# A change to a kernel

A Trainium2 kernel in Tile for eight cores. Each change is traced through the code before it is run; then its result is given, and at the end why.

## The inputs

From the reference program:

~~~python
kernel_name = 'mk_adj_resnorm_d2_adj_r2_045291'
_drawn_inputs = setup_float32
def setup_float32(seed: int=0):
    np.random.seed(seed)
    _w = jnp.asarray
    def _rec_inputs():
        import jax
        import jax.numpy as jnp
        _gk = jax.random.key(0)
        x = -8.776e-05 + 1 * jax.random.normal(jax.random.fold_in(_gk, 1), (10000, 128), jnp.float32)
        _a = jax.random.bernoulli(jax.random.fold_in(_gk, 2), 0.0002, (10000, 10000))
        _a = jnp.logical_or(_a, jnp.eye(10000, dtype=bool))
        _af = _a.astype(jnp.float32)
        _af = _af * jax.random.uniform(jax.random.fold_in(_gk, 3), (10000, 10000), jnp.float32, 0.05, 1)
        adj = _af
        return (x, adj)
    x, adj = _rec_inputs()
    def _L0_gnn_setup():
        import jax, jax.numpy as jnp
        import numpy as np
        N_USER = 10000
        N_ITEM = 10000
        HID = 128
        key = jax.random.key(0)
        k1, k2, k3, k4, k5, k6, k7 = jax.random.split(key, 7)
        scale = 1.0 / np.sqrt(HID)
        return {'user_feat': jax.random.normal(k1, (N_USER, HID), dtype=jnp.float32), 'item_feat': jax.random.normal(k2, (N_ITEM, HID), dtype=jnp.float32), 'adj': jax.random.uniform(k3, (N_USER, N_ITEM), dtype=jnp.float32), 'W_item': jax.random.uniform(k4, (HID, HID), dtype=jnp.float32, minval=-scale, maxval=scale), 'b_item': jax.random.uniform(k5, (HID,), dtype=jnp.float32, minval=-scale, maxval=scale), 'W_user': jax.random.uniform(k6, (HID, HID), dtype=jnp.float32, minval=-scale, maxval=scale), 'b_user': jax.random.uniform(k7, (HID,), dtype=jnp.float32, minval=-scale, maxval=scale)}
    _L0_gnn_all = _L0_gnn_setup()
    _L0_gnn_in = {k: v for k, v in _L0_gnn_all.items() if k in ('item_feat', 'W_item', 'b_item', 'W_user', 'b_user')}
    del _L0_gnn_all
    def _L1_gnn_setup():
        import jax, jax.numpy as jnp
        import numpy as np
        N = 4096
        F_IN = 128
        F_OUT = 128
        key = jax.random.key(0)
        k1, k2, k3 = jax.random.split(key, 3)
        H = jax.random.normal(k1, (N, F_IN), dtype=jnp.float32)
        A_tilde = jax.random.uniform(k2, (N, N), dtype=jnp.float32)
        limit = np.sqrt(6.0 / (F_IN + F_OUT)).astype(np.float32)
        W = jax.random.uniform(k3, (F_IN, F_OUT), dtype=jnp.float32, minval=-limit, maxval=limit)
        return {'H': H, 'A_tilde': A_tilde, 'W': W}
    _L1_gnn_all = _L1_gnn_setup()
    _L1_gnn_in = {k: v for k, v in _L1_gnn_all.items() if k in ('W',)}
    del _L1_gnn_all
    return {'x': x, 'adj': adj, 'L0_gnn_item_feat': _L0_gnn_in['item_feat'], 'L0_gnn_W_item': _L0_gnn_in['W_item'], 'L0_gnn_b_item': _L0_gnn_in['b_item'], 'L0_gnn_W_user': _L0_gnn_in['W_user'], 'L0_gnn_b_user': _L0_gnn_in['b_user'], 'L1_gnn_W': _L1_gnn_in['W']}
def setup_float32(seed=0):
    import zlib
    import numpy as np
    out = dict(_drawn_inputs(seed))
    spreads = {}
    factors = {}
    for name, (base, spread) in spreads.items():
        noise = np.random.default_rng([zlib.crc32(name.encode()), seed]).standard_normal(out[name].shape)
        drawn = base * np.exp(spread * noise) if base else spread * noise
        out[name] = jnp.asarray(drawn.astype(out[name].dtype))
    for name, factor in factors.items():
        out[name] = (out[name] * factor).astype(out[name].dtype)
    return out
def setup_inputs():
    return {k: jnp.asarray(v).astype(jnp.bfloat16) for k, v in setup_float32(0).items()}
~~~

## The kernel

This version passes the check below.

~~~python
import heapq
import concourse.bass as bass
from concourse import mybir
from concourse.masks import make_identity
BF, F32, U32 = mybir.dt.bfloat16, mybir.dt.float32, mybir.dt.uint32
ACTF = mybir.ActivationFunctionType
ALU = mybir.AluOpType
NT = 10
SLOTS = 42
DEPTH = 3
GROUPS = [list(range(8))]
def input_shard_spec():
    rows = (("core_a", "core_b", "hbm"), None)
    return {"x": rows, "adj": rows}
ORDER = (9, 0, 1, 2, 3, 4, 5, 6, 7, 8)
RELOAD = ((9, 5), (0, 5))
TILES = ORDER + tuple(t for t, _ in RELOAD)
HALVED = (1, 2, 3)
def _plan(slots=SLOTS, t0=8.7, f_end=16.9, a1=24.7, dt=7.75, mm=0.0664, y_lag=7.2, dvt=0.605):
    mms = lambda p: 8 if p < 9 else 7
    seq = [(i, p, h) for i in range(NT) for h in ((1, 2) if i in HALVED else (0,)) for p in range(10)]
    for i, (t, first) in enumerate(RELOAD):
        seq += [(NT + i, p, 0) for p in ORDER[first:]]
    dropped = {(t, p) for t, first in RELOAD for p in ORDER[first:]}
    nload = NT + len(RELOAD)
    arr = [t0, a1, a1 + dt + 1.0] + [None] * (nload - 3)
    clock = {"pe": 0.0, "dve": 0.0}
    tdone, have, l1end, y = {}, {}, [None] * NT, [None] * NT
    nfree, freed = slots, []
    ti = 0
    l1 = [0, 0]
    tr_at, w_at, chain = {}, {}, {}
    done2, order = set(), []
    while len(done2) < 100:
        eng = "pe" if clock["pe"] <= clock["dve"] else "dve"
        now = clock[eng]
        cands = []
        if eng == "dve":
            for t, (k, at) in chain.items():
                cands.append((at, 0, ("c", t, k)))
            if ti < len(seq):
                i, p, h = seq[ti]
                if arr[i] is not None and (h == 2 or nfree > 0 or freed):
                    at = arr[i] - (dt / 2 if h == 1 else 0)
                    if h != 2 and nfree == 0:
                        at = max(at, freed[0])
                    cands.append((at, 1, ("T", i, p, h)))
        else:
            for t, at in tr_at.items():
                cands.append((at, 0, ("tr", t)))
            for t, at in w_at.items():
                cands.append((at, 0, ("w", t)))
            i, p = l1
            t = ORDER[i] if i < NT else None
            if (t, p) in tdone:
                f = 0 if i else t0 + (f_end - t0) * (p + 1) / 10 + 2.2
                cands.append((max(f, tdone[t, p]), 1, ("l1", t, p)))
            best = None
            for t in ORDER:
                if l1end[t] is None:
                    continue
                for p in ORDER:
                    if (t, p) not in done2 and y[p] is not None and (t, p) in have:
                        k = (max(y[p], have[t, p], now), 2, ("l2", t, p))
                        if best is None or k[0] < best[0]:
                            best = k
            if best:
                cands.append(best)
        live = [c for c in cands if c[0] <= now + 1e-6]
        if not live:
            other = clock["dve" if eng == "pe" else "pe"]
            clock[eng] = min([c[0] for c in cands] + [max(other, now) + 0.05])
            continue
        _, _, op = min(live, key=lambda c: (c[1], c[0]))
        order.append(op)
        kind, t = op[0], op[1]
        if kind == "T":
            i, p, h = op[1:]
            t = TILES[i]
            if h != 2:
                if nfree > 0:
                    nfree -= 1
                else:
                    heapq.heappop(freed)
            clock[eng] = now + (0.34 if h else 0.74 if t == 9 else dvt)
            if h != 1:
                tdone[t, p] = have[t, p] = clock[eng] + 0.1
                if p == 9 and i + 3 < nload:
                    arr[i + 3] = max(arr[i + 2] + dt + 0.73, clock[eng] + 1.8 + dt)
            ti += 1
        elif kind == "c":
            if op[2] == 0:
                clock[eng] = now + (0.73 if t in ORDER[:3] else 1.05)
                chain[t] = (1, clock[eng] + 0.65)
            else:
                del chain[t]
                clock[eng] = now + 0.53
                y[t] = now + 0.53 + y_lag + (0.6 if t == ORDER[0] else 0)
        elif kind == "tr":
            del tr_at[t]
            if t not in ORDER[:3]:
                clock["dve"] = max(clock["dve"], now) + 0.26
            clock[eng] = now + 0.07
            w_at[t] = now + 0.5
        elif kind == "w":
            del w_at[t]
            clock[eng] = now + 0.27
            chain[t] = (0, now + 0.27 + 0.35)
        elif kind == "l1":
            clock[eng] = now + mms(op[2]) * mm
            if op[1:] in dropped:
                del have[op[1:]]
                heapq.heappush(freed, clock[eng] + 0.2)
            l1[1] += 1
            if op[2] == 9:
                l1[:] = [l1[0] + 1, 0]
                l1end[t] = clock[eng]
                tr_at[t] = clock[eng] + 0.45
        else:
            clock[eng] = now + mms(op[2]) * mm
            done2.add(op[1:])
            heapq.heappush(freed, clock[eng] + 0.2)
    cutoff = next(i for i, op in enumerate(order) if op[0] == "l2" and op[2] == ORDER[-1])
    rest = [op for op in order[cutoff:] if op[0] == "l2"]
    assert len(rest) == len(order) - cutoff
    rem = {}
    for op in rest:
        rem.setdefault(op[1], []).append(op)
    tiles, mixed = sorted(rem, key=lambda t: (len(rem[t]), t)), []
    if NT - 1 in tiles[-3:]:
        tiles.remove(NT - 1)
        tiles.insert(NT - 4, NT - 1)
    for k, t in enumerate(tiles):
        due = round((k + 1) * (len(rest) - 4) / len(tiles))
        while len(mixed) + len(rem[t]) < due:
            fillers = [u for u in tiles[k + 1:] if len(rem[u]) > 1]
            if not fillers:
                break
            busy = (k - 1) % 3 if k and mixed[-1][1] == tiles[k - 1] else -1
            filler = max(fillers, key=lambda u: (tiles.index(u) % 3 != busy, len(rem[u])))
            mixed.append(rem[filler].pop(0))
        mixed += rem[t]
    return order[:cutoff] + mixed
def _kts(p):
    if p < 9:
        return [(2 * h + cc, par, 4 * h + 2 * cc + par, 38 * h + 4 * p + 2 * cc + par)
                for h in range(2) for cc in range(2) for par in range(2)]
    return [(0, 0, 0, 36), (0, 1, 1, 37), (1, 0, 2, 74), (1, 1, 3, 75), (2, 0, 4, 76), (2, 1, 5, 77)]
def kernel(tc, ins, outs):
    nc = tc.nc
    x, adj, feat = ins["x"], ins["adj"], ins["L0_gnn_item_feat"]
    out = outs[0]
    order = _plan()
    with (
        tc.sbuf_pool(name="const", bufs=1) as cp,
        tc.sbuf_pool(name="raw", bufs=3) as rp,
        tc.sbuf_pool(name="pieces", bufs=SLOTS) as pp,
        tc.sbuf_pool(name="small", bufs=3) as sp,
        tc.psum_pool(name="acc2", bufs=1) as ps2,
        tc.psum_pool(name="acc1", bufs=2) as ps1,
        tc.psum_pool(name="epi", bufs=1) as pse,
        tc.psum_pool(name="epo", bufs=2) as pso,
    ):
        ident = cp.tile([128, 128], BF, name="ident")
        make_identity(nc, ident[:])
        zero = cp.tile([128, 512], BF, name="zero")
        nc.vector.memset(zero[:], 0.0)
        eps = cp.tile([128, 1], F32, name="eps")
        nc.vector.memset(eps[:], 1e-5)
        warm = cp.tile([128, 1], F32, name="warm")
        nc.scalar.activation(out=warm[:], in_=eps[:], func=ACTF.Sqrt)
        one_row = cp.tile([1, 128], BF, name="one_row")
        nc.vector.memset(one_row[:], 1.0)
        b_rows = cp.tile([1, 2, 128], BF, name="b_rows")
        biases = cp.tile([128, 2, 128], BF, name="biases")
        wi_n = cp.tile([128, 128], BF, name="wi_n")
        wu_n = cp.tile([128, 128], BF, name="wu_n")
        w1 = cp.tile([128, 128], BF, name="w1")
        xs = cp.tile([128, NT, 128], BF, name="xs")
        def load_params():
            g = nc.gpsimd
            g.memset(fleft[:], 0.0)
            g.memset(xs[96:128, 9, :], 0.0)
            for dst, src in short_x_parts():
                g.dma_start(out=dst, in_=src)
            g.dma_start(out=fleft[0::8, 0:128],
                        in_=bass.AP(feat, 1248 * 128, [[1250 * 128, 8], [128, 2], [1, 128]]))
            g.dma_start(out=fleft[0::8, 128:129], in_=ones16[:])
            g.memset(feats[:, :, 128:129], 1.0)
            nc.scalar.dma_start(out=b_rows[:, 0, :], in_=bass.AP(ins["L0_gnn_b_item"], 0, [[0, 1], [1, 128]]))
            nc.scalar.dma_start(out=b_rows[:, 1, :], in_=bass.AP(ins["L0_gnn_b_user"], 0, [[0, 1], [1, 128]]))
            nc.scalar.dma_start(out=wi_n[:], in_=ins["L0_gnn_W_item"][:, :])
            nc.scalar.dma_start(out=wu_n[:], in_=ins["L0_gnn_W_user"][:, :])
        def x_parts(lo, hi):
            for s in range(8):
                h, q = divmod(s, 4)
                yield (xs[16 * s:16 * s + 16, lo:hi, :],
                       bass.AP(x, (38 * h + 4 * lo + q) * 128, [[76 * 128, 16], [4 * 128, hi - lo], [1, 128]]))
        def short_x_parts():
            for s in range(6):
                row, step = (38 * (s // 2) + 36 + s % 2, 76) if s < 4 else (1216 + s - 4, 2)
                yield xs[16 * s:16 * s + 16, 9, :], bass.AP(x, row * 128, [[step * 128, 16], [1, 128]])
            yield xs[96:98, 9, :], x[1248:1250, :]
        feats = cp.tile([128, 78, 129], BF, name="feats")
        fleft = cp.tile([128, 129], BF, name="fleft")
        yt = [cp.tile([128, 8 if t < 9 else 6, 128], BF, name=f"yt{t}") for t in range(NT)]
        yleft = cp.tile([128, 128], BF, name="yleft")
        nc.gpsimd.memset(yleft[:], 0.0)
        ones16 = cp.tile([16, 1], BF, name="ones16")
        nc.vector.memset(ones16[:], 1.0)
        def after(op, gate):
            tc.add_manual_dep(op.ins, gate.ins.name,
                              mybir.DependencyInfo(mybir.DependencyClass.Sync, mybir.DependencyReason.DATA),
                              reason="placed by hand")
        bulk, held = [], {}
        def bulk_load(out, in_):
            d = nc.sync.dma_start(out=out, in_=in_)
            size = out.shape[0] * out.shape[1]
            ahead = size
            for prev, n in reversed(bulk):
                ahead += n
                if ahead > DEPTH * 128 * 2500:
                    after(d, prev)
                    held["by"] = prev
                    break
            bulk.append((d, size))
            return d
        def late_parts():
            yield from x_parts(1, 9)
            yield w1[:], ins["L1_gnn_W"][:, :]
        gates, late = {}, late_parts()
        def load(i):
            t = TILES[i]
            raw = rp.tile([128, 4, 2500], BF, name="raw")
            for q in range(4):
                if t < 9 or q < 2:
                    row, step = 4 * t + q, 38
                elif q == 2:
                    row, step = 1216, 1
                else:
                    nc.vector.memset(raw[:, 3, :].bitcast(U32), 0)
                    for a in range(4):
                        nc.gpsimd.dma_start(out=raw[32 * a:32 * a + 2, 3, :],
                                          in_=bass.AP(adj, 1248 * 10000 + 2500 * a, [[10000, 2], [1, 2500]]))
                    continue
                src = bass.AP(adj, row * 10000, [[2500, 4], [step * 10000, 32], [1, 2500]])
                gates[i, q] = bulk_load(raw[:, q, :], src)
                if i >= 1:
                    part = next(late, None)
                    if part is not None:
                        d = nc.sync.dma_start(out=part[0], in_=part[1])
                        if "by" in held:
                            after(d, held["by"])
            return raw
        def load_feats():
            st = rp.tile([128, 78, 128], BF, name="raw")
            later = []
            for n, (lo, hi) in enumerate(((0, 8), (38, 46), (8, 16), (46, 54), (16, 24), (54, 62),
                                          (24, 32), (62, 70), (32, 38), (70, 76))):
                src = bass.AP(feat, lo * 128, [[1250 * 128, 8], [76 * 128, 16], [1, (hi - lo) * 128]])
                bulk_load(st[:, lo:hi, :].rearrange("p s k -> p (s k)"), src)
                if n < 6:
                    nc.scalar.copy(out=feats[:, lo:hi, 0:128], in_=st[:, lo:hi, :])
                else:
                    later.append((lo, hi))
            src = bass.AP(feat, 1216 * 128, [[1250 * 128, 8], [2 * 128, 16], [1, 2 * 128]])
            nc.sync.dma_start(out=st[:, 76:78, :].rearrange("p s k -> p (s k)"), in_=src)
            later.append((76, 78))
            return [(feats[:, lo:hi, 0:128], st[:, lo:hi, :]) for lo, hi in later]
        pieces, lefts = {}, {}
        def transposes(t, p, raw, part):
            rw = raw[:].rearrange("p q n -> p (q n)").bitcast(U32)
            rq = rw.rearrange("p (qh x) -> p qh x", qh=8)
            body = rq[:, :, 0:608].rearrange("p qh (d hc cc) -> p hc cc qh d", d=16, hc=2)
            def put(dst, c, n, src):
                o = dst[:].rearrange("p c m two -> p (c m two)").bitcast(U32).rearrange("p (c m) -> p c m", m=128)[:, c:c + n]
                if t < 9:
                    lo, hi = ((0, 4), (0, 2), (2, 4))[part]
                    nc.vector.transpose(out=o.rearrange("p c (hb q d) -> p c q d hb", hb=2, q=4)[:, :, lo:hi],
                                        in_=src(2 * lo, 2 * hi))
                else:
                    nc.vector.transpose(out=o[:, :, 0:64].rearrange("p c (hb q d) -> p c q d hb", hb=2, q=2), in_=src(0, 4))
                    nc.vector.transpose(out=o[:, :, 64:96].rearrange("p c (hb d) -> p c d hb", hb=2), in_=src(4, 6))
                    nc.vector.transpose(out=o[:, :, 96:128], in_=src(6, 8))
            if part != 2:
                pieces[t, p] = pp.tile([128, 4, 128, 2], BF, name="pc")
            pc = pieces[t, p]
            if p < 9:
                put(pc, 0, 4, lambda a, b: body[:, :, 2 * p:2 * p + 2, a:b])
                return
            put(pc, 0, 2, lambda a, b: body[:, :, 18, a:b])
            put(pc, 2, 1, lambda a, b: rq[:, a:b, 608:624])
            if part != 1:
                lsrc = raw[:].rearrange("p q (h x) -> p (q h) x", h=2)[:, :, 1248:1250].unsqueeze(3).broadcast_to([128, 8, 2, 8])
                ldst = pc[:, 3, 0:64, :].rearrange("p a b -> p (a b)")
                if t < 9:
                    nc.vector.transpose(out=ldst.rearrange("p (hb q d) -> p q d hb", hb=2, q=4), in_=lsrc)
                else:
                    nc.vector.transpose(out=ldst[:, 0:64].rearrange("p (hb q d) -> p q d hb", hb=2, q=2), in_=lsrc[:, 0:4])
                    nc.vector.transpose(out=ldst[:, 64:96].rearrange("p (hb d) -> p d hb", hb=2), in_=lsrc[:, 4:6])
                    nc.vector.transpose(out=ldst[:, 96:128], in_=lsrc[:, 6:8])
        finish = {}
        for op in order:
            if op[0] == "l2":
                finish.pop(op[1], None)
                finish[op[1]] = True
        place = {t: divmod(k, 3)[::-1] for k, t in enumerate(finish)}
        def acc2_of(t, n=128):
            bank, col = place[t]
            return acc2[bank][:, 128 * col:128 * col + n]
        acc2 = [ps2.tile([128, 512], F32, name=f"acc2_{b}") for b in range(3)]
        x1d = cp.tile([128, NT, 128], F32, name="x1d")
        deg = cp.tile([128, NT, 2], F32, name="deg")
        uts = cp.tile([128, 7, 128], BF, name="uts")
        w3 = cp.tile([128, 3, 128], BF, name="w3")
        acc1, zt, xts, os_, chains = {}, {}, {}, {}, {}
        with tc.collective(replica_groups=GROUPS, shared_outs=[y[:] for y in yt] + [yleft[:]], sems=11) as cc:
            def mm1(t, p):
                if p == 0:
                    acc1[t] = ps1.tile([128, 129], F32, name="acc1")
                kts = _kts(p)
                for n, (c, par, _, f) in enumerate(kts):
                    nc.tensor.matmul(acc1[t][:], lhsT=pieces[t, p][:, c, :, par], rhs=feats[:, f, :],
                                     start=(p == 0 and n == 0), stop=False)
                if p == 9:
                    left = pieces[t, 9][:, 3, 0:64, :].rearrange("p a b -> p (a b)")
                    nc.tensor.matmul(acc1[t][:], lhsT=left, rhs=fleft[:], start=False, stop=True)
            def epi1_transpose(t):
                a = acc1[t]
                zb = sp.tile([128, 128], BF, name="zb")
                nc.scalar.copy(out=zb[:], in_=a[:, 0:128])
                rs = deg[:, t, 0:1]
                nc.scalar.copy(out=rs, in_=a[:, 128:129])
                bb = sp.tile([128, 128], BF if t in xts else F32, name="bb" if t in xts else "ubb")
                if t in xts:
                    nc.scalar.activation(out=bb[:], in_=biases[:, 0, :], func=ACTF.Copy, scale=rs)
                else:
                    nc.vector.scalar_tensor_tensor(out=bb[:], in0=biases[:, 0, :], scalar=rs, in1=uts[:, t - 2, :],
                                                   op0=ALU.mult, op1=ALU.add)
                ztp = pse.tile([128, 128], BF, name="ztp")
                nc.tensor.transpose(ztp[:], zb[:], ident[:])
                z = sp.tile([128, 128], BF, name="zt")
                nc.scalar.copy(out=z[:], in_=ztp[:])
                nc.scalar.activation(out=deg[:, t, 1:2], in_=rs, func=ACTF.Copy, scale=1e-5)
                zt[t] = (z, bb)
            def epi1_user(t):
                xtp = pse.tile([128, 128], BF, name="ztp")
                nc.tensor.transpose(xtp[:], xs[:, t, :], ident[:])
                xt = sp.tile([128, 128], BF, name="xt")
                nc.scalar.copy(out=xt[:], in_=xtp[:])
                xts[t] = xt[:]
            def users():
                tp = pse.tile([128, 7, 128], BF, name="ztp")
                for k in range(7):
                    nc.tensor.transpose(tp[:, k, :], xs[:, k + 2, :], ident[:])
                yield
                xt = cp.tile([128, 7, 128], BF, name="xt8")
                nc.scalar.copy(out=xt[:], in_=tp[:])
                yield
                os8 = [pso.tile([128, 4, 128], F32, name="o") for _ in range(2)]
                for k in range(7):
                    o = os8[k // 4][:, k % 4]
                    nc.tensor.matmul(o, lhsT=ident[:], rhs=biases[:, 1, :], start=True, stop=False)
                    nc.tensor.matmul(o, lhsT=xt[:, k, :], rhs=w3[:, 1, :], start=False, stop=True)
                yield
                for k in range(2):
                    nc.scalar.copy(out=uts[:, 4 * k:4 * k + 4 - k], in_=os8[k][:, 0:4 - k])
                yield
            def epi1_rest(t):
                z, bb = zt[t]
                n = 128 if t < 9 else 98
                o = pso.tile([128, 128], F32, name="o")
                if t in xts:
                    nc.tensor.matmul(o[:], lhsT=ident[:], rhs=biases[:, 1, :], start=True, stop=False)
                    nc.tensor.matmul(o[:], lhsT=xts[t], rhs=w3[:, 1, :], start=False, stop=False)
                    nc.tensor.matmul(o[:], lhsT=ident[:], rhs=bb[:], start=False, stop=False)
                nc.tensor.matmul(o[:], lhsT=z[:], rhs=w3[:, 0, :], start=t not in xts, stop=True)
                os_[t] = (o, n)
            def chain(t):
                o, n = os_[t]
                if t not in xts:
                    h = sp.tile([128, 128], F32, name="h")
                    nc.vector.tensor_tensor(out=h[:n], in0=o[:n], in1=zt[t][1][:n], op=ALU.add)
                    o = h
                v = sp.tile([128, 128], F32, name="v")
                nc.vector.scalar_tensor_tensor(out=v[:n], in0=o[:n], scalar=0.0, in1=xs[:n, t, :], op0=ALU.max, op1=ALU.add)
                st = sp.tile([128, nc.vector.BN_STATS_DIM], F32, name="st")
                nc.vector.bn_stats(out=st[:n], in_=v[:n])
                mv = sp.tile([128, nc.vector.BN_AGGR_DIM], F32, name="mv")
                nc.vector.bn_aggr(out=mv[:n], in_=st[:n])
                sd = sp.tile([128, 1], F32, name="sd")
                nc.scalar.activation(out=sd[:n], in_=mv[:n, 1:2], func=ACTF.Sqrt, scale=deg[:n, t, 0:1], bias=deg[:n, t, 1:2])
                yield
                r2 = sp.tile([128, 2], F32, name="r2")
                nc.vector.reciprocal(out=r2[:n, 0:1], in_=sd[:n])
                yb = cp.tile([128, 128], BF, name="send", bufs=4)
                nc.vector.tensor_scalar(out=yb[:n], in0=v[:n], scalar1=mv[:n, 0:1], scalar2=r2[:n, 0:1],
                                        op0=ALU.subtract, op1=ALU.mult)
                nc.vector.tensor_tensor(out=r2[:n, 1:2], in0=r2[:n, 0:1], in1=deg[:n, t, 0:1], op=ALU.mult)
                ns = 8 if t < 9 else 6
                inc = cc.remote_dma_broadcast_einops(
                    yt[t][:], yb[0:16 * ns], remote_sem=cc.sems[t],
                    repeat="R (s d) k -> S (R d) s k", sizes=dict(s=ns, d=16))
                cc.wait_inc(cc.sems[t], inc, acquire=[yt[t][:]])
                if t == 9:
                    inc = cc.remote_dma_broadcast_einops(
                        yleft[0::8], yb[96:98], remote_sem=cc.sems[10], repeat="R p k -> S (R p) k")
                    cc.wait_inc(cc.sems[10], inc, acquire=[yleft[:]])
                nc.gpsimd.tensor_scalar(out=x1d[:n, t, :], in0=v[:n], scalar1=mv[:n, 0:1], scalar2=r2[:n, 1:2],
                                        op0=ALU.subtract, op1=ALU.mult)
                yield
            def mm2(t, p):
                n = 128 if t < 9 else 98
                a = acc2_of(t, n)
                for c, par, ys, _ in _kts(p):
                    nc.tensor.matmul(a, lhsT=yt[p][:, ys, :], rhs=pieces[t, p][:, c, 0:n, par],
                                     start=False, stop=False, skip_group_check=True)
                if p == 9:
                    left = pieces[t, 9][:, 3, 0:64, :].rearrange("p a b -> p (a b)")
                    nc.tensor.matmul(a, lhsT=yleft[:], rhs=left[:, 0:n], start=False, stop=True, skip_group_check=True)
            def warm_up(n, gate=None):
                for i in range(n):
                    m = nc.tensor.matmul(acc2[i % 3][:], lhsT=zero[:, 0:128], rhs=zero[:], start=False, stop=False, skip_group_check=True)
                    if gate is not None and i == 0:
                        after(m, gate)
            def w_transposes():
                tp = pse.tile([128, 3, 128], BF, name="ztp")
                for i, src in enumerate((wi_n[:], wu_n[:], xs[:, ORDER[0], :])):
                    nc.tensor.transpose(tp[:, i, :], src, ident[:])
                nc.vector.tensor_copy(out=w3[:], in_=tp[:])
                for i in range(2):
                    o = pso.tile([128, 128], F32, name="o")
                    nc.tensor.matmul(o[:], lhsT=one_row[:], rhs=b_rows[:, i, :], start=True, stop=True)
                    nc.vector.tensor_copy(out=biases[:, i, :], in_=o[:])
                xts[ORDER[0]] = w3[:, 2, :]
            raws = {}
            def transpose_op(i, p, part):
                transposes(TILES[i], p, raws[i], part)
                if p == 9 and part != 1 and i + 3 < NT + len(RELOAD):
                    raws[i + 3] = load(i + 3)
            left2 = {t: 10 for t in range(NT)}
            us = users()
            last_send = max(i for i, op in enumerate(order) if op[0] == "c")
            with tc.manual_schedule(engines={mybir.EngineType.PE, mybir.EngineType.DVE, mybir.EngineType.SP}):
                raws[0] = load(0)
                load_params()
                feat_copies = load_feats()
                raws[1] = load(1)
                for dst, src in x_parts(0, 1):
                    after(nc.gpsimd.dma_start(out=dst, in_=src), gates[1, 0])
                raws[2] = load(2)
                for b in range(3):
                    nc.tensor.matmul(acc2[b][:], lhsT=zero[:, 0:128], rhs=zero[:], start=True, stop=False, skip_group_check=True)
                warm_up(8, gates[0, 1])
                for op in order[:last_send + 1]:
                    kind, t = op[:2]
                    if kind == "T":
                        transpose_op(*op[1:])
                        if op[1:3] == (0, 9):
                            for dst, src in feat_copies:
                                nc.vector.tensor_copy(out=dst, in_=src)
                    elif kind == "l1":
                        if t in ORDER[1:3] and op[2] == 8:
                            epi1_user(t)
                        mm1(t, op[2])
                        if op[1:] == (ORDER[0], 8):
                            w_transposes()
                    elif kind == "tr":
                        epi1_transpose(t)
                    elif kind == "w":
                        epi1_rest(t)
                        if t in ORDER[:3]:
                            warm_up((20, 0, 0)[ORDER.index(t)])
                        if t in ORDER[1:3]:
                            next(us)
                    elif kind == "c":
                        if op[2] == 0:
                            chains[t] = chain(t)
                        next(chains[t])
                        if t in ORDER[1:3] and op[2] == 0:
                            next(us)
                    else:
                        mm2(t, op[2])
                        left2[t] -= 1
        outk, pos = {}, 0
        flat = feats[:].rearrange("p s k -> p (s k)")
        for t in range(NT):
            n = 8 if t < 9 else 6
            outk[t] = flat[:, pos:pos + n * 128].rearrange("p (s k) -> p s k", k=128)
            pos += n * 128
        obs = rp.tile([128, NT, 128], BF, name="raw")
        outl = cp.tile([16, 128], BF, name="outl")
        with tc.collective(replica_groups=GROUPS, shared_outs=[feats[:], outl[:]], sems=11) as cc:
            def epi2(t):
                a2 = sp.tile([128, 128], BF, name="zb")
                nc.scalar.copy(out=a2[:], in_=acc2_of(t))
                yield
                n = 128 if t < 9 else 98
                o = pso.tile([128, 128], F32, name="o")
                nc.tensor.matmul(o[:], lhsT=a2[:], rhs=w1[:], start=True, stop=True)
                u = sp.tile([128, 128], F32, name="v")
                nc.vector.scalar_tensor_tensor(out=u[:n], in0=o[:n], scalar=0.0, in1=x1d[:n, t, :], op0=ALU.max, op1=ALU.add)
                st = sp.tile([128, nc.vector.BN_STATS_DIM], F32, name="st")
                nc.vector.bn_stats(out=st[:n], in_=u[:n])
                mv = sp.tile([128, nc.vector.BN_AGGR_DIM], F32, name="mv")
                nc.vector.bn_aggr(out=mv[:n], in_=st[:n])
                yield
                r = sp.tile([128, 2], F32, name="r2")
                nc.scalar.activation(out=r[:n, 0:1], in_=mv[:n, 1:2], func=ACTF.Sqrt, bias=deg[:n, t, 1:2])
                nc.vector.reciprocal(out=r[:n, 1:2], in_=r[:n, 0:1])
                ob = obs[:, t, :]
                nc.vector.tensor_scalar(out=ob[:n], in0=u[:n], scalar1=mv[:n, 0:1], scalar2=r[:n, 1:2],
                                        op0=ALU.subtract, op1=ALU.mult)
                ns = 8 if t < 9 else 6
                inc = cc.remote_dma_broadcast_einops(
                    outk[t], ob[0:16 * ns], remote_sem=cc.sems[t],
                    repeat="R (s d) k -> S (R d) s k", sizes=dict(s=ns, d=16))
                cc.wait_inc(cc.sems[t], inc, acquire=[outk[t]])
                if t == 9:
                    inc = cc.remote_dma_broadcast_einops(
                        outl[:], ob[96:98], remote_sem=cc.sems[10], repeat="R p k -> S (R p) k")
                    cc.wait_inc(cc.sems[10], inc, acquire=[outl[:]])
                store(t)
                yield
            def store(t):
                if t == 9:
                    nc.sync.dma_start(out=bass.AP(out, 1248 * 128, [[1250 * 128, 8], [128, 2], [1, 128]]), in_=outl[:])
                    nc.sync.dma_start(out=bass.AP(out, 1216 * 128, [[1250 * 128, 8], [2 * 128, 16], [1, 256]]),
                                      in_=outk[t][:, 4:6, :].rearrange("p s k -> p (s k)"))
                w = 4 if t < 9 else 2
                nc.sync.dma_start(out=bass.AP(out, 4 * t * 128, [[1250 * 128, 8], [38 * 128, 32], [1, w * 128]]),
                                  in_=outk[t][:, 0:2 * w, :].rearrange("p (h s) k -> p h (s k)", h=2))
            with tc.manual_schedule(engines={mybir.EngineType.PE, mybir.EngineType.DVE, mybir.EngineType.Activation}):
                active = []
                def advance():
                    for a in list(active):
                        a[1] += 1
                        if a[1] >= a[2][0]:
                            a[2].pop(0)
                            next(a[0])
                            if not a[2]:
                                active.remove(a)
                for op in order[last_send + 1:]:
                    if op[0] == "T":
                        transpose_op(*op[1:])
                        continue
                    t, p = op[1:]
                    mm2(t, p)
                    left2[t] -= 1
                    if left2[t] == 0:
                        g = epi2(t)
                        next(g)
                        advance()
                        active.append([g, 0, [1, 4]])
                    else:
                        advance()
                for a in active:
                    if len(a[2]) == 2:
                        next(a[0])
                for a in active:
                    next(a[0])
~~~

## The check

Each version is built for the chip and then run in the instruction-level simulator with its race detector on. The run must end, and the outputs must be finite and agree with the reference within bounds. A version can fail by a data race, a semaphore race, a deadlock, NaN or inf, wrong values, a read of memory that it has not written, or a refusal by the build. The simulator fills memory that was never written with NaN and refuses most reads of bytes that still belong to an earlier tile. Tile gives a tile its slot at its first write; tiles of one tag take their slots in the order in which the code first writes them, while other ready work may be reordered; a deadlock over slots is found when the kernel is built.

## Change 1, to the kernel above

~~~diff
--- before.py
+++ after.py
@@ -238,8 +238,12 @@
                 elif q == 2:
                     row, step = 1216, 1
                 else:
-                    nc.vector.memset(raw[:, 3, :].bitcast(U32), 0)
+                    if i == 0:
+                        nc.vector.memset(raw[:, 3, :].bitcast(U32), 0)
                     for a in range(4):
+                        if i:
+                            bulk_load(raw[32 * a + 2:32 * a + 32, 3, :],
+                                      bass.AP(adj, 2500 * a, [[10000, 30], [1, 2500]]))
                         nc.gpsimd.dma_start(out=raw[32 * a:32 * a + 2, 3, :],
                                           in_=bass.AP(adj, 1248 * 10000 + 2500 * a, [[10000, 2], [1, 2500]]))
                     continue
~~~

### Trace

1. There is a single hunk, in `load(i)`, in the `q == 3` branch that only `t == 9` takes.
   - The zeroing `nc.vector.memset(raw[:, 3, :].bitcast(U32), 0)` now runs only for `i == 0`.
   - For other `i`, four SP loads are added. They write partitions `32a+2:32a+32` of `raw[:, 3, :]` from adj rows 0..29, columns `2500a..2500a+2499`.
   - The gpsimd loads into `32a:32a+2` stay. Tag `raw` (3 bufs), the `bulk` list and the SP and DVE queues are touched.

2. Which loads take the branch? `TILES` is (9,0,1,...,8,9,0), so `TILES[i] == 9` at i=0 and i=10. Load 0 keeps its memset and its four small DMAs. Only load 10 changes. It is called from `transpose_op(7, 9, ...)`, inside the region where PE, DVE and SP are issued in code order.

3. Is any byte of raw 10 left unwritten? q=0, 1 and 2 are 128-partition loads. At q=3, a=0 writes 2..31 and gpsimd writes 0..1; a=1 writes 34..63 and 32..33; a=3 writes 98..127 and 96..97. The union is 128 partitions by 2500 columns, so the transposes meet no NaN fill.

4. Is the new source legal and in bounds? The largest element index is 29*10000 + 7500 + 2499, inside the core's 1250 by 10000 shard. Source and destination are both [30, 2500] bf16. The slowest dim of 30 gives 15 engines with a few descriptors each. The DMA partition start of 2 steps dim 0 only, as the Trainium skill requires of an SBUF-side pattern.

5. Do real adjacency values in place of zeros reach a result? `RELOAD` has (9, 5), and `ORDER[5:]` is (4,5,6,7,8), so reload pieces are p=4..8, all below 9. `put` for t=9 sends qh 6..7 to `o[:, :, 96:128]`. Each 32x32 block turns partition j of a quadrant into column 96+j. Valid rows j=0,1 land at m=96,97; the new data lands at m=98..127.

6. Who reads m=98..127 of these pieces?
   - `mm1` takes all 128 columns as lhsT, but tile 9 is the first in `ORDER`. Its layer-1 matmuls use pieces from load 0, emitted before `pieces[9, p]` is rebound by the reload transposes at the end of `seq`.
   - `mm2` takes `pieces[t, p][:, c, 0:n, par]` with `n = 98`. Columns 98..127 are never streamed.

7. Does `epi2(9)` read polluted PSUM? It copies `acc2_of(t)`, 128 columns. Columns 98..127 hold what the opening `zero` matmuls with `start=True` and the zero warm-ups wrote. `mm2` writes 98 columns only, so they remain zero, and later steps take `:n`.

8. Is the piece with p=9, whose layout includes `left`, affected? Tile 9's p=9 piece comes only from load 0, with the memset. That question ends there.

9. Do removed waits leave a race? The memset ordered the small DMAs after it, because they overlapped. Now the SP and gpsimd targets are disjoint in partitions, so no order between them is needed. The DVE transposes read q=3 of the same tile, so their RAW dependencies cover all eight DMAs through Tile's access history. `bulk_load` is an ordinary `nc.sync.dma_start` and is tracked too.

10. Is the slot freed in time? The `raw` order is raw0, st, raw1, raw2, ..., so raw10 is the twelfth tile and needs nine releases: raw0, st and raw1..raw7. The first raw10 write is emitted after the i=7, p=9 transposes, the last readers of raw7. The first write is still q=0 on SP. Gpsimd's small DMAs now wait on the slot rather than on the memset, and their code position is unchanged.

11. Can the throttle cycle? Each new load has size 75000 against a limit of 960000. For a=0, `ahead` is 75000, then 395000, 715000 and 1035000, so it waits on the third previous full load (load 10's q=0). For a=3 the three small ones bring 300000, then 620000, 940000, 1260000: again q=0. Every `after` points backward to an earlier SP DMA, so SP cannot wait on itself. Load 11's q=0 counts 320000 plus four smalls, 620000, then 940000, then 1260000, also backward.

12. Does `gates` or `late` shift? `gates[10, 3]` is never read; `late` has 9 parts, used up by loads 1 to 3.

13. Forecast: no fault was met. The riskiest new access is unrelated adjacency data in columns 98..127 of the reloaded tile-9 pieces, closed by `0:n` with `n = 98` in `mm2`. The version should pass.

Verdict before the run: it passes the check (chance of passing: 93 in 100).

### Result

The version passed the check.

## Why change 1 passed

A near version read memory that it had not written, or went out of bounds:

~~~text
concourse.bass_interp.WorkerFailure: Worker process crashed during simulation: 1 (exit code 1), 2 (exit code 1), 3 (exit code 1), 4 (exit code 1), 5 (exit code 1), 6 (exit code 1), 7 (exit code 1), 8 (exit code 1)
Worker 1 raised RuntimeError: Attempt to read data for sbuf tensor raw_1660 (id: 196) accessed memory that's potentially conflicting with
- raw_1107 (line 234, id: 133)
(The other workers' errors are in this exception's `raised`, and on stderr.)
~~~

From that version to this one:

~~~diff
--- before.py
+++ after.py
@@ -239,7 +239,10 @@
                     row, step = 1216, 1
                 else:
-                    if i < NT:
+                    if i == 0:
                         nc.vector.memset(raw[:, 3, :].bitcast(U32), 0)
                     for a in range(4):
+                        if i:
+                            bulk_load(raw[32 * a + 2:32 * a + 32, 3, :],
+                                      bass.AP(adj, 2500 * a, [[10000, 30], [1, 2500]]))
                         nc.gpsimd.dma_start(out=raw[32 * a:32 * a + 2, 3, :],
                                           in_=bass.AP(adj, 1248 * 10000 + 2500 * a, [[10000, 2], [1, 2500]]))
~~~

The weak spot is the quarter `raw[:, 3, :]` of the second load of tile 9. The small gpsimd loads fill only partitions `32 * a:32 * a + 2`, yet `put` transposes all 128 partitions with `src(6, 8)`, so all 128 must have been written in this tile.

In the near version the memset stood under `if i < NT:`. Load 0 still had it, but load 10, which is `RELOAD`'s tile 9, did not. Partitions 2..31 of each group of 32 then still belonged to the slot's earlier tile, and the message says so: a read of `raw_1660` "potentially conflicting with" `raw_1107`. The message names no instruction; the reader is likely the transpose of that quarter.

Here `bulk_load(raw[32 * a + 2:32 * a + 32, 3, :], ...)` writes exactly those 30 partitions, four times, so the tile is wholly written. The values are adj rows 0..29, not zeros, but they land in piece columns 98..127. `mm2` streams `0:n` with `n = 98` for tile 9, and `mm1` has used tile 9's pieces from load 0 only. The rule that decides the case, that bytes of an earlier tile may not be read, is the check's own and shows in the message.

The trace in hindsight. The forecast was right. Step 3 decided it: the 30-row and 2-row writes together cover 128 partitions. Steps 5 and 6 close the values.

Step 11 holds. With 320000 per full load its sums are right, and the third full load back from a=0 is q=0, since q=0, q=1 and q=2 precede it. For load 11's q=0, "300000" of smalls plus its own 320000 gives 620000, 940000 (q=2), 1260000 (q=1), backward as claimed.

The result settles the doubts over slot release and the throttle for the simulator only; the chip is not run.

To carry over. When a memset that fills the unused partitions of a rotating tile is made conditional, check for every load that other writes cover each partition a full-width transpose reads, and that values no longer zero fall in columns later sliced away.
